# A change to a kernel

A Trainium2 kernel in Tile for eight cores. Each change is traced through the code before it is run; then its result is given, and at the end why.

## The inputs

From the reference program:

~~~python
kernel_name = 'mk_decoder_preln_d1_seqx_r8_bef544'
~~~

The reference program's inputs, by name, type and shape, before any split over the cores:

~~~text
x: bfloat16 [4, 256, 128]
ctx_1024: bfloat16 [4, 256, 128]
L0_attn_Wq: bfloat16 [128, 128]
L0_attn_Wk: bfloat16 [128, 128]
L0_attn_Wv: bfloat16 [128, 128]
L0_attn_Wo: bfloat16 [128, 128]
L0_xattn_W_kv: bfloat16 [128, 256]
L0_xattn_W_q: bfloat16 [128, 128]
L0_xattn_W_proj: bfloat16 [128, 128]
L0_xattn_b_proj: bfloat16 [128]
L0_ffn_gate_w: bfloat16 [128, 8]
L0_ffn_w1: bfloat16 [8, 128, 512]
L0_ffn_b1: bfloat16 [8, 512]
L0_ffn_w2: bfloat16 [8, 512, 128]
L0_ffn_b2: bfloat16 [8, 128]
~~~

## The kernel

This version passes the check below.

~~~python
import numpy as np
import ml_dtypes
import concourse.bass as bass
import concourse.tile as tile
from concourse import mybir
BF = mybir.dt.bfloat16
F32 = mybir.dt.float32
U32 = mybir.dt.uint32
ACT = mybir.ActivationFunctionType
ALU = mybir.AluOpType
NP_BF = ml_dtypes.bfloat16
GROUPS = [list(range(8))]
SC = 8.0**-0.5
def input_shard_spec():
    b = ("core_a", "core_b")
    return {"x": (b, None, None), "ctx_1024": (b, None, None)}
def _tables():
    inv = 1.0 / 10000.0 ** (np.arange(0, 8, 2, dtype=np.float32) / 8)
    fr = np.outer(np.arange(256, dtype=np.float32), inv)
    emb = np.concatenate([fr, fr], -1)
    cos = np.tile(np.cos(emb).T, (16, 1)).reshape(128, 2, 1, 128)
    sin = np.tile(np.sin(emb).T, (16, 1)).reshape(128, 2, 1, 128)
    P = np.zeros((8, 8), np.float32)
    for i in range(4):
        P[i, i + 4] = -1.0
        P[i + 4, i] = 1.0
    PT = np.kron(np.eye(16, dtype=np.float32), P).T
    hm = np.zeros((128, 4), np.float32)
    hm[np.arange(128), (np.arange(128) // 8) % 4] = 1.0
    tri = np.triu(np.ones((128, 128), np.float32))
    c1 = np.concatenate([np.eye(128), PT, hm], 1)
    cs = np.concatenate([cos, sin], 2).reshape(128, 4, 128)
    sel, tab = [], []
    for h in range(2):
        sel.append(np.concatenate([np.eye(128)[:, h::2], -1e30 * (1.0 - tri[:, h::2])], 1))
        tab.append(np.concatenate([cs, cs[:, :, h::2]], 2).reshape(128, 768))
    pair = np.zeros((4, 8, 128), np.float32)
    for b in range(4):
        pair[b, 2 * b : 2 * b + 2, :] = 1.0 / 256.0
    neg = -1e30 * (1.0 - tri.T)
    return neg.astype(NP_BF), c1.astype(NP_BF), np.stack(sel).astype(NP_BF), np.stack(tab).astype(NP_BF), pair
def kernel(tc, ins, outs):
    nc = tc.nc
    with tc.sbuf_pool(name="sb", bufs=1) as sb, tc.psum_pool(name="ps", bufs=1) as ps, tc.manual_schedule():
        _body(tc, nc, ins, outs[0], sb, ps)
def _body(tc, nc, ins, out, sb, ps):
    x, ctx = ins["x"], ins["ctx_1024"]
    negn, c1n, seln, tabn, pairn = _tables()
    negd = nc.inline_tensor(negn, name="negd")
    c1d = nc.inline_tensor(c1n, name="c1d")
    seld = nc.inline_tensor(seln, name="seld")
    tabd = nc.inline_tensor(tabn, name="tabd")
    paird = nc.inline_tensor(pairn, name="paird")
    V, S, G, T = nc.vector, nc.scalar, nc.gpsimd, nc.tensor
    def sbt(shape, dt, name):
        return sb.tile(shape, dt, name=name)
    def weight(name, w=128):
        return sbt([128, w], BF, name)
    xs, cx = sbt([128, 2, 128], BF, "xs"), sbt([128, 2, 128], BF, "cx")
    wkk, wq, wv, wo, xwq, xwp = (weight(n) for n in ("wkk", "wq", "wv", "wo", "xwq", "xwp"))
    wkv = weight("wkv", 256)
    c1, sel, tab = weight("c1", 260), weight("sel"), weight("tab", 768)
    pairt = sbt([8, 128], F32, "pairt")
    bpr, gw = weight("bpr"), weight("gw", 8)
    w1, w2 = sbt([128, 8, 512], BF, "w1"), sbt([128, 8, 4, 128], BF, "w2")
    b1, b2 = weight("b1", 512), weight("b2", 1024)
    rcv, ev = sbt([8, 9], F32, "rcv"), sbt([128, 8, 128], BF, "ev")
    epsc, ones, onesf = sbt([128, 1], F32, "epsc"), weight("ones"), sbt([8, 1], F32, "onesf")
    nhalf = sbt([128, 1], F32, "nhalf")
    vz = [sbt([128, 2, 8, 17], BF, f"vz{i}") for i in range(2)]
    ident, isel, nmask = c1[:, 0:128], sel[:, 0:64], sel[:, 64:128]
    cst = tab[:].rearrange("p (a c) -> p a c", a=4)
    hme = sbt([128, 4, 64], BF, "hme")
    s = [ps.tile([128, 512], F32, name=f"s{i}") for i in range(4)]
    ownB, xpB = ps.tile([128, 512], F32, name="ownB"), ps.tile([128, 4, 128], F32, name="xpB")
    pa_cm = tc.psum_pool(name="pa", bufs=1)
    pa = pa_cm.__enter__()
    ownA, xpA = pa.tile([128, 512], F32, name="ownA"), pa.tile([128, 2, 128], F32, name="xpA")
    own = [ownA, ownB]
    po = [w[:, 0:136].rearrange("p (r c) -> p r c", c=17) for w in own]
    nq, oTp = [w[:, 136:200] for w in own], [w[:, 200:264] for w in own]
    pl, prl = ownB[0:1, 264:273], ownB[:, 273:282]
    HALF = [slice(0, 64), slice(64, 128)]
    xp = [xpA[HALF[0]], xpB[HALF[1], 0:2, :]]
    xpAf, xpBf = (w[:].rearrange("p a b -> p (a b)") for w in (xpA, xpB))
    L = ins
    S.preload_act_table_set("natural_log_exp_and_others")
    nc.sync.dma_start(out=xs[:], in_=x[0].rearrange("(t p) d -> p t d", p=128))
    for dst, src in ((c1, c1d[:, :]), (wkk, L["L0_attn_Wk"][:, :]), (wq, L["L0_attn_Wq"][:, :]), (wv, L["L0_attn_Wv"][:, :])):
        nc.scalar.dma_start(out=dst[:], in_=src)
    half = nc.sync.snap(nc.sync.partition_id() % 2)
    for dst, src in (
        (sel[:], seld[bass.ds(half, 1)].rearrange("o p f -> (o p) f")),
        (tab[:], tabd[bass.ds(half, 1)].rearrange("o p f -> (o p) f")),
        (wo[:], L["L0_attn_Wo"][:, :]),
        (cx[:], ctx[0].rearrange("(t p) d -> p t d", p=128)),
        (wkv[:], L["L0_xattn_W_kv"][:, :]),
        (xwq[:], L["L0_xattn_W_q"][:, :]),
        (xwp[:], L["L0_xattn_W_proj"][:, :]),
    ):
        nc.sync.dma_start(out=dst, in_=src)
    for v in vz:
        G.memset(v[:, :, :, 8:9], 1.0)
    G.memset(epsc[:], 1e-5)
    G.memset(nhalf[:], -0.5)
    G.memset(ones[:], 1.0)
    G.memset(onesf[:], 1.0)
    for a in (bpr, b1, b2):
        G.memset(a[:].bitcast(U32), 0)
    for dst, src in (
        (bpr[0:1, :], L["L0_xattn_b_proj"].rearrange("(o d) -> o d", o=1)),
        (b1[0:8, :], L["L0_ffn_b1"][:, :]),
        (w1[:], L["L0_ffn_w1"].rearrange("e h f -> h e f")),
        (gw[:], L["L0_ffn_gate_w"][:, :]),
        (b2[0:1, :], L["L0_ffn_b2"].rearrange("(o e) d -> o (e d)", o=1)),
        (w2[:], L["L0_ffn_w2"].rearrange("e (p c) d -> p e (c d)", c=4)),
    ):
        nc.sync.dma_start(out=dst, in_=src)
    pid = G.partition_id()
    G.tensor_copy(out=hme[:], in_=c1[:, 256:260].unsqueeze(2).broadcast_to([128, 4, 64]))
    G.dma_start(out=pairt[:], in_=paird[bass.ds(pid // 2, 1)].rearrange("o p f -> (o p) f"))
    cc_cm = tc.collective(replica_groups=GROUPS, sems=2, shared_outs=[rcv[:], ev[:]])
    cc = cc_cm.__enter__()
    xn, xnT = sbt([128, 2, 128], BF, "xn"), sbt([128, 2, 192], BF, "xnT")
    kq = [sbt([128, 192], BF, f"kq{t}") for t in range(2)]
    qb = [sbt([128, 4, 64], BF, f"qb{t}") for t in range(2)]
    st6, mv = sbt([128, 6, 6], F32, "st6"), sbt([128, 6, 2], F32, "mv")
    rs, lnv = sbt([128, 6], F32, "rs"), sbt([128, 6], F32, "lnv")
    wT = {n: sbt([128, k, 128], BF, n + "T") for n, k in (("k", 2), ("q", 2), ("v", 1), ("o", 1))}
    def transposed(n, w, p):
        T.matmul(out=p, lhsT=w[:], rhs=c1[:, 0 : p.shape[1]])
        S.copy(out=wT[n][:].rearrange("p a b -> p (a b)"), in_=p)
    def stats(i, xin, r):
        V.bn_stats(out=st6[r, i, :], in_=xin)
        V.bn_aggr(out=mv[r, i, :], in_=st6[r, i, :])
    def rstd_act(i, r):
        S.activation(out=lnv[r, i : i + 1], in_=mv[r, i, 1:2], func=ACT.Ln, bias=epsc[r])
        S.activation(out=rs[r, i : i + 1], in_=lnv[r, i : i + 1], func=ACT.Exp, scale=-0.5)
    def rstd_pool(i, r):
        G.tensor_tensor(out=lnv[r, i : i + 1], in0=mv[r, i, 1:2], in1=epsc[r], op=ALU.add)
        G.tensor_tensor(out=rs[r, i : i + 1], in0=lnv[r, i : i + 1], in1=nhalf[r], op=ALU.pow)
    xTp = [ownA[:, 0:192], xpAf[:, 0:192]]
    kqp = [ownB[:, 0:384], xpBf[:, 0:384]]
    def kq_psum(t):
        return kqp[t].rearrange("p (r c) -> p r c", r=2)
    def kq_mm(t):
        p = kq_psum(t)
        for r in range(2):
            T.matmul(out=p[:, r, 0:128], lhsT=wT["k"][:, r, :], rhs=xnT[:, t, 0:128])
        for r in range(2):
            T.matmul(out=p[:, r, 128:192], lhsT=wT["q"][:, r, :], rhs=xnT[:, t, 128:192])
    def kq_rope(t):
        t12 = sbt([128, 2, 192], BF, f"t12{t}")
        V.tensor_tensor(out=t12[:], in0=kq_psum(t), in1=cst[:, 2 * t : 2 * t + 2, :], op=ALU.mult)
        V.tensor_tensor(out=kq[t][:], in0=t12[:, 0, :], in1=t12[:, 1, :], op=ALU.add)
        V.tensor_tensor(out=qb[t][:], in0=kq[t][:, 128:192].unsqueeze(1).broadcast_to([128, 4, 64]), in1=hme, op=ALU.mult)
    def values(v, xT, w, p):
        for t in range(2):
            T.matmul(out=p[t], lhsT=xT[t], rhs=w)
        for t in range(2):
            for h in range(2):
                S.copy(out=v[:, t, :, 9 * h : 9 * h + 8], in_=p[t][:, 64 * h : 64 * h + 64].rearrange("p (r d) -> p r d", d=8))
    P = [[sbt([128, 2, 8, 2, 64], BF, f"P{k}{t}") for t in range(2)] for k in range(2)]
    rl = sbt([128, 4, 8], F32, "rl")
    on = [sbt([128, 64], BF, f"on{i}") for i in range(4)]
    oT = [sbt([128, 64], BF, f"oT{i}") for i in range(4)]
    def mask(t, g):
        o = s[g][:, 256 * t : 256 * t + 256].rearrange("p (j q) -> p j q", j=4)
        T.matmul(out=o, lhsT=ident, rhs=nmask.unsqueeze(1).broadcast_to([128, 4, 64]), start=True, stop=False)
    def scores(t, half):
        for b in range(t + 1):
            for g in (half, half + 2):
                T.matmul(
                    out=s[g][:, 256 * b : 256 * b + 256],
                    lhsT=kq[b][32 * g : 32 * g + 32, 0:128],
                    rhs=qb[t][32 * g : 32 * g + 32],
                    start=False,
                    stop=b == t,
                    tile_position=(32 * g, 0),
                )
    def exps(t, k, half, nb):
        for h in range(2):
            S.activation(
                out=P[k][t][:, 0:nb, 4 * half : 4 * half + 4, h, :],
                in_=s[half + 2 * h][:, 0 : 256 * nb].rearrange("p (b r q) -> p b r q", b=nb, q=64),
                func=ACT.Exp,
                scale=SC,
            )
    def pv(t, k, half, nb):
        for r in range(4 * half, 4 * half + 4):
            for b in range(nb):
                T.matmul(out=po[t][:, r, :], lhsT=P[k][t][:, b, r].rearrange("p h q -> p (h q)"), rhs=vz[k][:, b, r, :], start=b == 0, stop=b == nb - 1)
    def recip(t, k):
        V.reciprocal(out=rl[:, 2 * k + t, :], in_=po[t][:, :, 8])
    def divide(t, k, h):
        r = HALF[h]
        V.tensor_tensor(
            out=on[2 * k + t][r].rearrange("p (r d) -> p r d", d=8),
            in0=po[t][r, :, 9 * h : 9 * h + 8],
            in1=rl[r, 2 * k + t, :].unsqueeze(2).broadcast_to([64, 8, 8]),
            op=ALU.mult,
        )
    def turn(t, k):
        for h, r in enumerate(HALF):
            T.matmul(out=oTp[t][r, :], lhsT=on[2 * k + t][r], rhs=ident[r, r], tile_position=(64 * h, 64 * h))
    def turned(t, k):
        V.tensor_copy(out=oT[2 * k + t][:], in_=oTp[t])
    def first(t, k):
        o = xp[t][:, k, :]
        T.matmul(out=o, lhsT=isel, rhs=xs[:, t, :], start=True, stop=False)
        if k:
            T.matmul(out=o, lhsT=oT[t][:], rhs=wT["o"][:, 0, :], start=False, stop=False)
            T.matmul(out=o, lhsT=ones[:, 0:64], rhs=bpr[:], start=False, stop=False)
    def project(t, k):
        T.matmul(out=xp[t][:, k, :], lhsT=oT[2 * k + t][:], rhs=xwp[:] if k else wT["o"][:, 0, :], start=False, stop=True)
    xc, dg = sbt([128, 2, 128], BF, "xc"), sbt([128, 2, 64], BF, "dg")
    nT, qx = [sbt([128, 64], BF, f"nT{t}") for t in range(2)], [sbt([128, 64], BF, f"qx{t}") for t in range(2)]
    def moments(t, k, rstd):
        r, i = HALF[t], 2 + 2 * k + t
        stats(i, xp[t][:, k, :], r)
        rstd(i, r)
    def centre(t, k):
        r, i = HALF[t], 2 + 2 * k + t
        V.tensor_scalar(out=xc[r, k, :], in0=xp[t][:, k, :], scalar1=mv[r, i, 0:1], scalar2=None, op0=ALU.subtract)
    def diag(t, k):
        r, i = HALF[t], 2 + 2 * k + t
        V.tensor_scalar(out=dg[r, k, :], in0=ident[r, r], scalar1=rs[r, i : i + 1], scalar2=None, op0=ALU.mult)
    def normT(t, k):
        r = HALF[t]
        T.matmul(out=nq[t], lhsT=xc[r, k, :], rhs=dg[r, k, :])
    def xquery(t):
        T.matmul(out=nq[t], lhsT=xwq[:], rhs=nT[t][:])
    def copied(o, t):
        V.tensor_copy(out=o[t][:], in_=nq[t])
    xkb, xkz = sbt([128, 256], BF, "xkb"), sbt([128, 4, 256], BF, "xkz")
    cxT = sbt([128, 256], BF, "cxT")
    def xscores(t, half):
        for b in range(2):
            for j in range(4):
                for g in (half, half + 2):
                    T.matmul(
                        out=s[g][:, 256 * b + 64 * j : 256 * b + 64 * j + 64],
                        lhsT=xkz[32 * g : 32 * g + 32, j, b * 128 : b * 128 + 128],
                        rhs=qx[t][32 * g : 32 * g + 32],
                        tile_position=(32 * g, 0),
                    )
    ALL = slice(0, 128)
    stats(0, xs[:, 0, :], ALL)
    stats(1, xs[:, 1, :], ALL)
    for t in range(2):
        S.activation(out=lnv[:, t : t + 1], in_=mv[:, t, 1:2], func=ACT.Ln, bias=epsc[:])
    for t in range(2):
        S.activation(out=rs[:, t : t + 1], in_=lnv[:, t : t + 1], func=ACT.Exp, scale=-0.5)
    transposed("k", wkk, s[0][:, 0:256])
    transposed("q", wq, s[1][:, 0:256])
    for t in range(2):
        V.tensor_scalar(out=xn[:, t, :], in0=xs[:, t, :], scalar1=mv[:, t, 0:1], scalar2=rs[:, t : t + 1], op0=ALU.subtract, op1=ALU.mult)
    mask(0, 2)
    for t in range(2):
        T.matmul(out=xTp[t][:, 0:128], lhsT=xn[:, t, :], rhs=ident)
        T.matmul(out=xTp[t][:, 128:192], lhsT=xn[:, t, :], rhs=isel)
        if t == 0:
            V.tensor_copy(out=xnT[:, 0, :], in_=xTp[0])
        else:
            S.copy(out=xnT[:, 1, :], in_=xTp[1])
    mask(0, 0)
    mask(0, 1)
    kq_mm(0)
    kq_rope(0)
    kq_mm(1)
    kq_rope(1)
    transposed("v", wv, ownA[:, 0:128])
    for t in range(2):
        T.matmul(out=s[3][:, 128 * t : 128 * t + 128], lhsT=cx[:, t, :], rhs=ident)
    S.copy(out=cxT[:], in_=s[3][:, 0:256])
    values(vz[0], [xnT[:, t, 0:128] for t in range(2)], wT["v"][:, 0, :], [xpA[:, t, :] for t in range(2)])
    mask(0, 3)
    scores(0, 0)
    exps(0, 0, 0, 1)
    scores(0, 1)
    exps(0, 0, 1, 1)
    T.matmul(out=ownB[:, 0:256], lhsT=wkv[:, 0:128], rhs=cxT[:])
    S.copy(out=xkb[:], in_=ownB[:, 0:256])
    for j in range(4):
        G.tensor_tensor(out=xkz[:, j, :], in0=xkb[:], in1=hme[:, j, 0:1].broadcast_to([128, 256]), op=ALU.mult)
    transposed("o", wo, xpBf[:, 0:128])
    first(0, 0)
    pv(0, 0, 0, 1)
    mask(1, 0)
    mask(1, 2)
    pv(0, 0, 1, 1)
    recip(0, 0)
    scores(1, 0)
    exps(1, 0, 0, 2)
    divide(0, 0, 0)
    divide(0, 0, 1)
    mask(1, 1)
    mask(1, 3)
    scores(1, 1)
    exps(1, 0, 1, 2)
    turn(0, 0)
    turned(0, 0)
    first(1, 0)
    project(0, 0)
    moments(0, 0, rstd_act)
    centre(0, 0)
    pv(1, 0, 0, 2)
    pv(1, 0, 1, 2)
    recip(1, 0)
    values(vz[1], [cxT[:, 128 * t : 128 * t + 128] for t in range(2)], wkv[:, 128:256], [s[2 + t][:, 0:128] for t in range(2)])
    divide(1, 0, 0)
    diag(0, 0)
    normT(0, 0)
    divide(1, 0, 1)
    copied(nT, 0)
    xquery(0)
    turn(1, 0)
    turned(1, 0)
    copied(qx, 0)
    project(1, 0)
    xscores(0, 0)
    exps(0, 1, 0, 2)
    moments(1, 0, rstd_pool)
    xscores(0, 1)
    exps(0, 1, 1, 2)
    first(0, 1)
    centre(1, 0)
    diag(1, 0)
    normT(1, 0)
    copied(nT, 1)
    xquery(1)
    copied(qx, 1)
    pv(0, 1, 0, 2)
    pv(0, 1, 1, 2)
    xscores(1, 0)
    exps(1, 1, 0, 2)
    recip(0, 1)
    divide(0, 1, 0)
    divide(0, 1, 1)
    xscores(1, 1)
    exps(1, 1, 1, 2)
    first(1, 1)
    turn(0, 1)
    turned(0, 1)
    project(0, 1)
    moments(0, 1, rstd_pool)
    centre(0, 1)
    pv(1, 1, 0, 2)
    gwf, ssum = sbt([128, 8], F32, "gwf"), sbt([128, 2], F32, "ssum")
    hT = sbt([128, 8, 4, 128], BF, "hT")
    def summed(t):
        V.tensor_scalar(out=nT[t][:], in0=nq[t], scalar1=1.0, scalar2=0.0, op0=ALU.mult, op1=ALU.add, accum_out=ssum[:, t : t + 1])
    def bias(k):
        h = s[k][:].rearrange("p (e c q) -> p e c q", e=2, q=64)
        for c in range(4):
            T.matmul(out=h[:, :, c, :], lhsT=b1[:, bass.ds(c, 128, 4)], rhs=ident[:, 2 * k : 2 * k + 2].unsqueeze(2).broadcast_to([128, 2, 64]), start=c == 0, stop=False)
    def hidden(t, k):
        h = s[k][:].rearrange("p (e c q) -> p e c q", e=2, q=64)
        for e in range(2):
            for c in range(4):
                T.matmul(out=h[:, e, c, :], lhsT=w1[:, 2 * k + e, bass.ds(c, 128, 4)], rhs=nT[t][:], start=False, stop=e == 1 and c == 3)
        S.activation(out=hT[:, 2 * k : 2 * k + 2, :, 64 * t : 64 * t + 64], in_=h, func=ACT.Gelu)
    x2s = sbt([128, 128], F32, "x2s")
    V.tensor_copy(out=gwf[:], in_=gw[:])
    V.tensor_copy(out=x2s[HALF[0]], in_=xp[0][:, 1, :])
    bias(0)
    pv(1, 1, 1, 2)
    recip(1, 1)
    ok, okc, cnt = sbt([128, 32], F32, "ok"), sbt([128, 32], F32, "okc"), sbt([128, 1], BF, "cnt")
    rlf = rl[:].rearrange("p a b -> p (a b)")
    G.tensor_scalar(out=okc[:], in0=rlf, scalar1=1e-25, scalar2=1e25, op0=ALU.max, op1=ALU.min)
    V.tensor_tensor(out=ok[:], in0=okc[:], in1=rlf, op=ALU.is_equal)
    V.tensor_scalar(out=okc[:], in0=ok[:], scalar1=1.0, scalar2=0.0, op0=ALU.mult, op1=ALU.add, accum_out=cnt[:])
    diag(0, 1)
    normT(0, 1)
    summed(0)
    pa_cm.__exit__(None, None, None)
    pb_cm = tc.psum_pool(name="pb", bufs=1, reuse_waits="tile")
    pb = pb_cm.__enter__()
    py = pb.tile([128, 8, 128], F32, name="py")
    def outp(k):
        for e in (2 * k, 2 * k + 1):
            for c in range(4):
                T.matmul(out=py[:, e, :], lhsT=hT[:, e, c, :], rhs=w2[:, e, c, :], start=False, stop=c == 3 and e in (3, 7))
    bias(2)
    hidden(0, 0)
    divide(1, 1, 0)
    divide(1, 1, 1)
    turn(1, 1)
    turned(1, 1)
    project(1, 1)
    moments(1, 1, rstd_pool)
    bias(1)
    centre(1, 1)
    V.tensor_copy(out=x2s[HALF[1]], in_=xp[1][:, 1, :])
    hidden(0, 2)
    hidden(0, 1)
    bias(3)
    hidden(0, 3)
    for n in range(2):
        T.matmul(out=py[:, 4 * n : 4 * n + 4, :], lhsT=ones[:], rhs=b2[:, 512 * n : 512 * n + 512], start=True, stop=False)
    diag(1, 1)
    normT(1, 1)
    summed(1)
    T.matmul(out=pl[:, 8:9], lhsT=cnt[:], rhs=ones[:, 0:1])
    for t in range(2):
        T.matmul(out=pl[:, 0:8], lhsT=ssum[:, t : t + 1], rhs=gwf[:], start=t == 0, stop=t == 1)
    lg = sbt([1, 9], F32, "lg")
    V.tensor_copy(out=lg[:], in_=pl)
    inc = cc.remote_dma_broadcast_einops(rcv[:], lg[:], remote_sem=cc.sems[0], repeat="R p e -> S (R p) e")
    cc.wait_inc(cc.sems[0], inc, acquire=[rcv[:]])
    bias(0)
    hidden(1, 0)
    bias(2)
    hidden(1, 2)
    T.matmul(out=prl[:, 0:8], lhsT=pairt[:], rhs=rcv[:, 0:8])
    T.matmul(out=prl[0:1, 8:9], lhsT=onesf[:], rhs=rcv[:, 8:9])
    m8, i8 = sbt([128, 8], F32, "m8"), sbt([128, 8], U32, "i8")
    V.max(out=m8[:], in_=prl[:, 0:8])
    V.max_index(out=i8[:], in_max=m8[:], in_values=prl[:, 0:8])
    V.tensor_scalar(out=i8[0:1, 0:2], in0=i8[0:1, 0:2], scalar1=7, scalar2=None, op0=ALU.min)
    bias(1)
    hidden(1, 1)
    outp(0)
    bias(3)
    hidden(1, 3)
    outp(2)
    outp(1)
    outp(3)
    cw, dm, fl = sbt([128, 2], F32, "cw"), sbt([128, 1], F32, "dm"), sbt([1, 1], U32, "fl")
    y1, xf = sbt([128, 128], F32, "y1"), sbt([128, 128], BF, "xf")
    def chosen():
        V.tensor_tensor(out=dm[:], in0=m8[:, 0:1], in1=m8[:, 1:2], op=ALU.subtract)
        S.activation(out=dm[:], in_=dm[:], func=ACT.Tanh, scale=0.5)
        for j, a in enumerate((0.5, -0.5)):
            G.tensor_scalar(out=cw[:, j : j + 1], in0=dm[:], scalar1=a, scalar2=0.5, op0=ALU.mult, op1=ALU.add)
        _, idx = nc.values_load_multi_w_load_instructions(
            i8[0:1, 0:2], engines=[mybir.EngineType.DVE], min_val=0, max_val=7, skip_runtime_bounds_check_because="clamped to 0..7 above"
        )
        return idx
    def combine(idx):
        for j, (a, b) in enumerate(((x2s, y1), (y1, xf))):
            V.scalar_tensor_tensor(
                out=b[:], in0=py[:, bass.ds(idx[j], 1), :].rearrange("p o d -> p (o d)"), scalar=cw[:, j : j + 1], in1=a[:], op0=ALU.mult, op1=ALU.add
            )
    idx = chosen()
    V.tensor_scalar(out=fl[:], in0=prl[0:1, 8:9], scalar1=8 * 4096.0, scalar2=None, op0=ALU.not_equal)
    combine(idx)
    def exact():
        AX = mybir.AxisListType.X
        neg, hm16 = weight("neg"), sbt([128, 16], F32, "hm16")
        qT, qm, pf, pT = weight("eqT"), weight("eqm"), weight("epf", 256), weight("epT", 256)
        eo, eoT, en, enT = weight("eo"), weight("eoT"), weight("en"), weight("enT")
        mx, den = sbt([128, 1], F32, "emx"), sbt([128, 1], F32, "eden")
        isf, sums = sbt([128, 64], F32, "isf"), sbt([128, 128], F32, "sums")
        x1, x2 = sbt([128, 128], F32, "ex1"), sbt([128, 128], F32, "ex2")
        nc.sync.dma_start(out=neg[:], in_=negd[:, :])
        V.tensor_reduce(out=hm16[:], in_=ident.rearrange("p (j d) -> p j d", d=8), op=ALU.add, axis=AX)
        V.tensor_copy(out=isf[:], in_=isel)
        def heads(k, t, keys):
            for j in range(16):
                V.tensor_scalar(out=qm[:], in0=qT[:], scalar1=hm16[:, j : j + 1], scalar2=None, op0=ALU.mult)
                n = 128 * len(keys)
                for b, key in enumerate(keys):
                    last = k == 0 and b == t
                    T.matmul(out=s[0][:, 128 * b : 128 * b + 128], lhsT=qm[:], rhs=key, start=True, stop=not last)
                    if last:
                        T.matmul(out=s[0][:, 128 * b : 128 * b + 128], lhsT=ident, rhs=neg[:], start=False, stop=True)
                V.tensor_reduce(out=mx[:], in_=s[0][:, 0:n], op=ALU.max, axis=AX)
                V.tensor_scalar(out=mx[:], in0=mx[:], scalar1=-SC, scalar2=None, op0=ALU.mult)
                S.activation(out=pf[:, 0:n], in_=s[0][:, 0:n], func=ACT.Exp, bias=mx[:], scale=SC)
                V.tensor_reduce(out=den[:], in_=pf[:, 0:n], op=ALU.add, axis=AX)
                V.reciprocal(out=den[:], in_=den[:])
                for b in range(len(keys)):
                    T.matmul(out=s[1][:, 128 * b : 128 * b + 128], lhsT=pf[:, 128 * b : 128 * b + 128], rhs=ident)
                V.tensor_copy(out=pT[:, 0:n], in_=s[1][:, 0:n])
                for b in range(len(keys)):
                    v = vz[k][:, b, j % 8, 9 * (j // 8) : 9 * (j // 8) + 8]
                    T.matmul(out=s[2][:, 0:8], lhsT=pT[:, 128 * b : 128 * b + 128], rhs=v, start=b == 0, stop=b == len(keys) - 1)
                V.tensor_scalar(out=eo[:, 8 * j : 8 * j + 8], in0=s[2][:, 0:8], scalar1=den[:], scalar2=None, op0=ALU.mult)
            T.matmul(out=s[3][:, 0:128], lhsT=eo[:], rhs=ident)
            V.tensor_copy(out=eoT[:], in_=s[3][:, 0:128])
        def normed(xin):
            stats(0, xin, ALL)
            rstd_pool(0, ALL)
            V.tensor_scalar(out=en[:], in0=xin, scalar1=mv[:, 0, 0:1], scalar2=rs[:, 0:1], op0=ALU.subtract, op1=ALU.mult)
            T.matmul(out=s[3][:, 0:128], lhsT=en[:], rhs=ident)
        for t in range(2):
            qp = s[0][:, 0:256].rearrange("p (r c) -> p r c", r=2)
            for r in range(2):
                T.matmul(out=qp[:, r, :], lhsT=wT["q"][:, r, :], rhs=xnT[:, t, 0:128])
            e12 = sbt([128, 2, 128], F32, f"e12{t}")
            V.tensor_tensor(out=e12[:], in0=qp, in1=cst[:, 2 * t : 2 * t + 2, 0:128], op=ALU.mult)
            V.tensor_tensor(out=qT[:], in0=e12[:, 0, :], in1=e12[:, 1, :], op=ALU.add)
            heads(0, t, [kq[b][:, 0:128] for b in range(t + 1)])
            T.matmul(out=s[3][:, 0:128], lhsT=eoT[:], rhs=wT["o"][:, 0, :])
            V.tensor_tensor(out=x1[:], in0=s[3][:, 0:128], in1=xs[:, t, :], op=ALU.add)
            normed(x1[:])
            V.tensor_copy(out=enT[:], in_=s[3][:, 0:128])
            T.matmul(out=s[3][:, 0:128], lhsT=xwq[:], rhs=enT[:])
            V.tensor_copy(out=qT[:], in_=s[3][:, 0:128])
            heads(1, t, [xkb[:, 128 * b : 128 * b + 128] for b in range(2)])
            T.matmul(out=s[3][:, 0:128], lhsT=ones[:], rhs=bpr[:], start=True, stop=False)
            T.matmul(out=s[3][:, 0:128], lhsT=eoT[:], rhs=xwp[:], start=False, stop=True)
            V.tensor_tensor(out=x2[:], in0=s[3][:, 0:128], in1=x1[:], op=ALU.add)
            T.matmul(out=s[3][HALF[t], 0:128], lhsT=isf[:], rhs=x2[:])
            V.tensor_copy(out=x2s[HALF[t]], in_=s[3][HALF[t], 0:128])
            normed(x2[:])
            V.tensor_reduce(out=ssum[:, t : t + 1], in_=s[3][:, 0:128], op=ALU.add, axis=AX)
            T.matmul(out=s[3][:, 0:64], lhsT=en[:], rhs=isel)
            V.tensor_copy(out=nT[t][:], in_=s[3][:, 0:64])
        V.tensor_tensor(out=ssum[:, 0:1], in0=ssum[:, 0:1], in1=ssum[:, 1:2], op=ALU.add)
        V.tensor_scalar(out=ssum[:, 0:1], in0=ssum[:, 0:1], scalar1=1.0 / 256.0, scalar2=None, op0=ALU.mult)
        V.tensor_copy(out=sums[:], in_=ssum[:, 0:1].broadcast_to([128, 128]))
        T.matmul(out=prl[:, 0:8], lhsT=sums[:], rhs=gwf[:])
        V.max(out=m8[:], in_=prl[:, 0:8])
        V.max_index(out=i8[:], in_max=m8[:], in_values=prl[:, 0:8])
        V.tensor_scalar(out=i8[0:1, 0:2], in0=i8[0:1, 0:2], scalar1=7, scalar2=None, op0=ALU.min)
        for n in range(2):
            T.matmul(out=py[:, 4 * n : 4 * n + 4, :], lhsT=ones[:], rhs=b2[:, 512 * n : 512 * n + 512], start=True, stop=False)
        for k in range(4):
            for t in range(2):
                bias(k)
                hidden(t, k)
            outp(k)
        combine(chosen())
    _, (flag,) = nc.values_load_multi_w_load_instructions(fl[0:1, 0:1], min_val=0, max_val=1)
    with tc.If(flag, preferred_fallthrough_block=False):
        exact()
    pb_cm.__exit__(None, None, None)
    inc = cc.remote_dma_broadcast_einops(ev[:], xf[:], remote_sem=cc.sems[1], repeat="R p f -> S p R f")
    cc.wait_inc(cc.sems[1], inc, acquire=[ev[:]])
    cc_cm.__exit__(None, None, None)
    nc.sync.dma_start(out=out.rearrange("b (p h) d -> p b (h d)", h=2), in_=ev[:].rearrange("p (b h) d -> p b (h d)", h=2))
~~~

## The check

Each version is built for the chip and then run in the instruction-level simulator with its race detector on. The run must end, and the outputs must be finite and agree with the reference within bounds. A version can fail by a data race, a semaphore race, a deadlock, NaN or inf, wrong values, a read of memory that it has not written, or a refusal by the build. The simulator fills memory that was never written with NaN and refuses most reads of bytes that still belong to an earlier tile. Tile gives a tile its slot at its first write; tiles of one tag take their slots in the order in which the code first writes them, while other ready work may be reordered; a deadlock over slots is found when the kernel is built. The race detector takes semaphore waits and drains, with what follows from them, as order. Queue order serves between TensorE's matmuls and transposes, except in the row-tile case below; on another engine it does not order a compute instruction's write after an earlier compute instruction's read, whatever the distance. It also counts as data races, when nothing orders them, two engines on one PSUM bank and 32-partition quadrant, reads included; two matmuls from different row tiles of one tiling mode into one bank and quadrant; and two Pool instructions in which different Q7 cores both read or both write the same 16 partitions, the cores being counted from each operand's start partition. A wait on an engine's compute instruction covers its earlier compute instructions. Most reads of SBUF or PSUM bytes last written under another tensor's name are refused, padding included.

## Change 1, to the kernel above

~~~diff
--- before.py
+++ after.py
@@ -105,6 +105,8 @@
     G.memset(nhalf[:], -0.5)
     G.memset(ones[:], 1.0)
     G.memset(onesf[:], 1.0)
+    big = sbt([128, 1], F32, "big")
+    G.memset(big[:], 100.0)
     for a in (bpr, b1, b2):
         G.memset(a[:].bitcast(U32), 0)
     for dst, src in (
@@ -184,7 +186,7 @@
                 out=P[k][t][:, 0:nb, 4 * half : 4 * half + 4, h, :],
                 in_=s[half + 2 * h][:, 0 : 256 * nb].rearrange("p (b r q) -> p b r q", b=nb, q=64),
                 func=ACT.Exp,
-                scale=SC,
+                scale=SC, bias=big[:],
             )
     def pv(t, k, half, nb):
         for r in range(4 * half, 4 * half + 4):
~~~

### Trace

1. Hunk 1 adds an SBUF tile `big`, [128, 1] F32, under its own tag, and a Pool memset to 100.0. Hunk 2 gives both activations inside `exps` the operand `bias=big[:]`. These write `P[k][t]`, reading PSUM banks `s[half]` and `s[half+2]`. No semaphore, shape or index changes.

2. Is `big` legal and written in time? `G.memset(big[:], 100.0)` stands before the first `exps(0, 0, 0, 1)` and covers all 128 partitions. Its reader is ScalarE, and Tile makes the Pool-to-ScalarE wait from the tracked access. A per-partition pointer bias is a normal ACTIVATE operand; `epsc` already serves so for `Ln`. Its Pool neighbours write other tiles, `onesf` and `bpr`. The tile adds 4 bytes per partition before padding. No race or refusal arises here.

3. What does the exponential now compute? The Trainium skill (ScalarE: Activation LUTs) states `func(scale * in + bias)`, with the affine in fp32. For a score near 0 this is exp(100), about 2.7e43. The largest fp32 is about 3.4e38, reached near exp(88.7). An unmasked entry stays finite only if its scaled score is below about -11.3. Scores from a normalised x will mostly lie far above that, so unmasked P is inf. Masked entries are -1e30 times 0.354 plus 100, giving 0.

4. First trip, `exps(0, 0, 0, 1)`: h=0 reads bank 0, h=1 reads bank 2, and `P[0][0][:, 0:1, 0:4, h, :]` receives inf wherever key does not exceed query. Middle trip `exps(1, 0, 0, 2)` fills both blocks: block 0 is unmasked, so all of it is inf. BF16 has the same exponent range and keeps inf.

5. What follows in `pv(0, 0, 0, 1)`? Values of both signs in `vz[0]` times inf give inf minus inf, so NaN in most sums; the ones column gives inf. `recip(0, 0)` yields 0, and `divide` multiplies NaN or inf by 0: NaN. `turn` spreads it through the identity product, `first`/`project` put it in `xp`, and `moments`, `nT`, `qx` and the later `exps(0, 1, 0, 2)` carry NaN. The last trip, `exps(1, 1, 1, 2)`, is NaN as well.

6. Does the guard catch this? `rl` for k=0 is 0; clipping to 1e-25 makes `is_equal` false. For k=1 NaN compares unequal under either clipping rule. `cnt` is 0, so `prl[0:1, 8:9]` sums to 0 over eight cores and `fl` is 1 against 32768. The columns 0:8 of `pl` are NaN but separate from column 8. All cores see the same count, so all enter `exact()`.

7. Could the fallback repair the output? It calls `S.activation` with `bias=mx[:]`, not `exps`. Its inputs `kq`, `xnT`, `vz`, `xkb`, `wT` and `xs` precede the overflow and are finite. It rewrites `x2s`, `nT`, `ssum`, `prl`, `m8`, `i8`, `hT` and `py`; `bias(k)` starts at c == 0 and `py` restarts from b2 with `start=True`, so NaN in PSUM is overwritten rather than added to. `combine(chosen())` rewrites `y1` and `xf` before the broadcast. The final output can therefore be finite and close to the reference.

8. What of the indices before the fallback? `max_index` on NaN may give an unmatched index; the clamp `scalar1=7` with `op0=ALU.min` keeps the loads in range. The Trainium skill does not say what NaN does in that search.

9. Step 7 settles the output only. The check names NaN or inf as a failure, and that class includes values met on the way. Inf is written by the first `exps` and NaN by the first `pv`, long before `fl` is loaded; `exact()` cannot undo those writes.

10. Weighing: access order and operands hold. The fault met first is overflow in the first exponential, certain on every schedule. The opposing possibility is that only final outputs are judged, in which case `exact()` would likely restore them. The forecast is failure by non-finite intermediate values.

Verdict before the run: it produces NaN or inf (chance of passing: 37 in 100).

### Result

The version produced NaN or inf.

~~~text
concourse.bass_interp.WorkerFailure: Worker process crashed during simulation: 1 (exit code 1), 2 (exit code 1), 3 (exit code 1), 4 (exit code 1), 5 (exit code 1), 6 (exit code 1), 7 (exit code 1), 8 (exit code 1)
Worker 1 raised bass_rust.NonfiniteError: dt.float32@s0_130_set:[[512, 128], [1, 256]]_acted has 16383 nonfinite elements, 49.9969482421875%
(The other workers' errors are in this exception's `raised`, and on stderr.)
~~~

## Trying a fix

Steps 3 and 4 found it: worker 1 reports 16383 nonfinite of 128 × 256 = 32768 elements. For `h` = 0 the causal mask leaves 4 × 4096 = 16384 unmasked, so likely one stayed finite. The common factor cancels in `divide`; it only has to fit fp32.

~~~diff
--- before.py
+++ after.py
@@ -107,5 +107,5 @@
     G.memset(onesf[:], 1.0)
     big = sbt([128, 1], F32, "big")
-    G.memset(big[:], 100.0)
+    G.memset(big[:], 1.0)
     for a in (bpr, b1, b2):
         G.memset(a[:].bitcast(U32), 0)
~~~

With 1.0 every exponential grows by only 2.72, masked entries remain 0, and numerator and ones column share the factor, so it cancels up to BF16 rounding. Denominators have wide room inside the guard's 1e-25 to 1e25. The 4-byte tile and its Pool-to-ScalarE wait remain. A remaining risk is a changed rounding near an expert tie, or an ordering fault hidden behind the early stop; both look small. Chance of passing: 94 in 100.

The patched version passed the check.

The pass confirms that exponentials shifted by 1.0 stay finite and the outputs hold; the patched version was not run on a chip. The patch cures the overflow, keeps the bias operand and gives up the size of the shift. "it only has to fit fp32" is too narrow: the factor must also keep `rl` within 1e-25 to 1e25, or `exact()` is entered. The cause's `h` = 0 is that of `_tables`; in `exps`, `h` picks the bank. A bias from the scores' maximum would also bound the argument, but not per query as in `heads`: in `exps` the partitions are keys, so the bias must be one value on all partitions to cancel in `divide`.

## Why change 1 failed

A constant added inside an exponential cancels in the later division only while the exponential itself stays finite. The Trainium skill (ScalarE: Activation LUTs) gives the rule behind this: the bias is added in fp32 before the function is applied. Before the change nothing was added in `exps`, so a scaled score had to pass about 88.7 by itself to overflow.

On a chip only the checker objects: by the code, zeros in `rl` fail the 1e-25 clip, `fl` becomes 1, and `exact()` recomputes the output from finite inputs. Not run.

The trace in hindsight. The deciding steps are 3 and 4. Step 4 is slightly false in "inf wherever key does not exceed query": the count in the message is one short of the unmasked places, so likely one is finite, and step 3 had left room for it. Its "so all of it is inf" for block 0 of the middle trip is too strong for the same reason. Step 7 is false where it says that all of the fallback's inputs "precede the overflow": `xkb`, `wT["o"]` and `vz[1]` are written after the first `exps`; they are finite because they do not depend on `P`.

The result settles the doubt of steps 9 and 10: intermediates are judged, and the run stops at the activation, before any `pv`. The repair that step 7 expects of `exact()` was therefore never reached in the failing run, and the pass of the patched version does not test it with nonfinite earlier values. No second fault showed.

To carry over. When a change adds a bias to an exponential, compute the largest argument against fp32's limit near 88.7, and judge the first activation result itself, because a later fallback does not excuse a nonfinite intermediate under this check.
